# A change to a kernel

A Trainium2 kernel in raw Bass. Each change is traced through the code before it is run; then its result is given, and at the end why.

## The inputs

From the reference program:

~~~python
kernel_name = 'mk_xattn_ffn_d4_seqx_r8_7e9906'
~~~

The reference program's inputs, by name, type and shape:

~~~text
x: float32 [8, 128, 256]
ctx_2048: float32 [8, 128, 256]
L0_xattn_ln_w: float32 [256]
L0_xattn_ln_b: float32 [256]
L0_xattn_wq: float32 [2048, 256]
L0_xattn_wq_scale: float32 []
L0_xattn_q_in_scale: float32 [256]
L0_xattn_wqx: float32 [2048, 256]
L0_xattn_wqx_scale: float32 []
L0_xattn_qx_in_scale: float32 [256]
L0_xattn_wk: float32 [1024, 256]
L0_xattn_wk_scale: float32 []
L0_xattn_k_in_scale: float32 [256]
L0_xattn_wv: float32 [1024, 256]
L0_xattn_wv_scale: float32 []
L0_xattn_v_in_scale: float32 [256]
L0_xattn_w_kv_x: float32 [2048, 256]
L0_xattn_qln_w: float32 [128]
L0_xattn_qln_b: float32 [128]
L0_xattn_kln_w: float32 [128]
L0_xattn_kln_b: float32 [128]
L0_xattn_qxln_w: float32 [128]
L0_xattn_qxln_b: float32 [128]
L0_xattn_kxln_w: float32 [128]
L0_xattn_kxln_b: float32 [128]
L0_xattn_wproj: float32 [256, 4096]
L0_xattn_proj_w_scale: float32 []
L0_xattn_proj_in_scale: float32 []
L0_xattn_proj_smooth: float32 [4096]
L0_ffn_gate_weight: float32 [32, 256]
L0_ffn_gate_up_proj: float32 [32, 192, 256]
L0_ffn_down_proj: float32 [32, 256, 96]
L0_ffn_layer_alpha: float32 []
L1_xattn_q_w: float32 [256, 2048]
L1_xattn_q_b: float32 [2048]
L1_xattn_k_w: float32 [256, 2048]
L1_xattn_k_b: float32 [2048]
L1_xattn_v_w: float32 [256, 2048]
L1_xattn_v_b: float32 [2048]
L1_xattn_ki_w: float32 [256, 2048]
L1_xattn_ki_b: float32 [2048]
L1_xattn_vi_w: float32 [256, 2048]
L1_xattn_vi_b: float32 [2048]
L1_xattn_o_w: float32 [2048, 256]
L1_xattn_o_b: float32 [256]
L1_xattn_nq_s: float32 [2048]
L1_xattn_nkt_s: float32 [2048]
L1_xattn_nki_s: float32 [2048]
L1_ffn_Wr: float32 [256, 8]
L1_ffn_br: float32 [8]
L1_ffn_Wd: float32 [8, 256, 16]
L1_ffn_bd: float32 [8, 16]
L1_ffn_Wu: float32 [8, 16, 256]
L1_ffn_bu: float32 [8, 256]
L2_xattn_Wh: float32 [2, 128, 128]
L2_xattn_wg_w: float32 [256, 256]
L2_xattn_wo_w: float32 [256, 256]
L2_xattn_gn_gamma: float32 [256]
L2_xattn_gn_beta: float32 [256]
L2_ffn_w1: float32 [1024, 256]
L2_ffn_w2: float32 [256, 1024]
L3_xattn_Wq: float32 [256, 2048]
L3_xattn_Wk: float32 [256, 512]
L3_xattn_Wv: float32 [256, 512]
L3_xattn_Wo: float32 [2048, 256]
L3_xattn_q_norm_w: float32 [128]
L3_xattn_k_norm_w: float32 [128]
L3_ffn_gate_w: float32 [8, 256]
L3_ffn_w1: float32 [8, 256, 176]
L3_ffn_w2: float32 [8, 176, 256]
L3_ffn_w3: float32 [8, 256, 176]
L3_ffn_sw1: float32 [256, 176]
L3_ffn_sw2: float32 [176, 256]
L3_ffn_sw3: float32 [256, 176]
~~~

## The kernel

This version passes the check below. Parts that the changes do not touch are left out, as marked.

~~~python
from contextlib import ExitStack, contextmanager
import concourse.bass as bass
import numpy as np
from concourse import mybir
from concourse.alu_op_type import AluOpType as ALU
F32 = mybir.dt.float32
F32R = mybir.dt.float32r
BF16 = mybir.dt.bfloat16
U16 = mybir.dt.uint16
ACT = mybir.ActivationFunctionType
X = mybir.AxisListType.X
P = 128
TILES = 8
# ... lines 14 to 21 left out
ROUND_INT = 1.5 * 2.0 ** 23
# ... lines 23 to 25 left out
    def sb(self, name, shape, dtype=F32):
        return self.ctx.enter_context(self.nc.sbuf_tensor(f"{self.phase}_{name}", [P] + list(shape), dtype))
    def bank(self, name):
        return self.ctx.enter_context(self.nc.psum_tensor(name, [P, BANK], F32))
    def sem(self, name):
        return self.nc.alloc_semaphore(name=name)
# ... lines 32 to 98 left out
class TokenNorm:
    RING = 2
    def __init__(self, mem, res, name, rows, out, banks, eps=1e-5, again=None):
# ... lines 102 to 141 left out
    def scalar(self, a):
        for t in range(TILES):
            a.wait_ge(self.turned, t + 1)
            turned = self.banks[t % self.RING]
            if self.again:
                w, b = self.again
                for c in range(KC):
                    done = a.activation(self.out[:, c, t * P:(t + 1) * P], turned[:, c * P:(c + 1) * P],
                                        ACT.Identity, scale=self.res.col(w, c), bias=self.res.col(b, c))
# ... lines 151 to 164 left out
        self.sem = mem.sem(name)
# ... lines 166 to 171 left out
def layer0_attention(nc, top, res, w, before):
# ... lines 173 to 182 left out
    with phase_memory(nc, "l0a") as mem:
# ... lines 184 to 391 left out
        def _(v):
# ... lines 393 to 402 left out
            for i, (scale, weight) in enumerate((("qx", "wqx"), ("q", "wq"), ("k", "wk"), ("v", "wv"))):
                s = res.col(f"L0_xattn_{scale}_in_scale", 0, KC)
# ... lines 405 to 537 left out
        def _(act):
# ... lines 539 to 542 left out
            for t in range(TILES):
                act.wait_ge(rows_turned, t + 1)
                for c in range(KC):
                    done = act.activation(ln_t[:, c, t * P:(t + 1) * P], proj_bank[t % 2][:, c * P:(c + 1) * P],
                                          ACT.Identity, scale=res.col("L0_xattn_ln_w", c), bias=res.col("L0_xattn_ln_b", c))
                done.then_inc(ln_ready, 1)
            act.wait_ge(scales_ready, 1)
            def high(n):
                kind, u, core = chunk_kind(n)
                cols = slice(u * BANK, (u + 1) * BANK)
                if kind == "v":
                    act.wait_ge(kv_loaded["v"], 32)
                    for c in range(KC):
                        done = act.activation(wv[0][:, c, cols], raw_kv["v"][:, c, cols], ACT.Copy,
                                              scale=in_scale[:, 3, c:c + 1])
# ... lines 558 to 570 left out
            def square(b, n):
                projected.wait(act, projected.at(b, NORMED[n] + 1))
                var_ready.wait(act, b * NN + n)
                act.activation(squares[:, :, 0:P], heads(bank_of(b, NORMED[n])), ACT.Square, scale=float(P) ** -0.5)\
# ... lines 575 to 579 left out
            def keep_turned(b, n):
# ... lines 581 to 583 left out
                if kind == "q":
                    scored.wait(act, scored.at(b, u))
                    act.activation(q_t[:], turn_bank[:], ACT.Identity, scale=q_affine[:, core, 0:1],
                                   bias=q_affine[:, core, 1:2]).then_inc(turned_out.sem, 1)
                else:
                    scored.wait(act, scored.at(b - 1, 2 * u + 2))
                    name = "kln" if core else "kxln"
                    act.activation(k_t[:, u, :], turn_bank[:], ACT.Identity, scale=res.col(f"L0_xattn_{name}_w"),
                                   bias=res.col(f"L0_xattn_{name}_b")).then_inc(turned_out.sem, 1)
            def exponentials(b, a):
# ... lines 594 to 597 left out
                for h in range(HU):
                    done = act.activation(probs[:, a % 2, h * P:(h + 1) * P], score_bank[:, h * P:(h + 1) * P],
                                          ACT.Exp, bias=neg_max[:, a, h:h + 1], accum_out=row_sum[:, a, h:h + 1])
# ... lines 601 to 620 left out
            def scale_probs(b, a):
                inv_ready.wait(act, inv_ready.at(b, a + 1))
                for h in range(HU):
                    pr = probs[:, a % 2, h * P:(h + 1) * P]
                    done = act.activation(pr, pr, ACT.Copy, scale=row_inv[:, a, h:h + 1])
# ... lines 626 to 676 left out
class Gate:
    def __init__(self, mem, res, name, n, weights, norm, bank):
# ... lines 679 to 684 left out
        self.bias = None
# ... lines 686 to 699 left out
    def softmax(self, v, bias=None):
        v.wait_ge(self.logits_made, 1)
        logits = self.view()
        if bias is not None:
            row, number = bias
# ... lines 705 to 759 left out
    PAIRS = [8, 9]
# ... lines 761 to 1045 left out
def layer1_attention(nc, top, res, w, bias, before):
    EPS, PAIR = 1e-6, 2 * P
    PAIRS, GROUPS, NU, NA = TILES // 2, 4, 8, 8
# ... lines 1049 to 1068 left out
    with phase_memory(nc, "l1a") as mem:
# ... lines 1070 to 1097 left out
        ctx_t = bias.ctx_pairs
# ... lines 1099 to 1178 left out
        def _(pe):
            def project(kind, p, u):
# ... lines 1181 to 1184 left out
                if kind == "k" and p == 0 and u == 0:
                    pe.wait_ge(bias.ctx_loaded, 16)
# ... lines 1187 to 1306 left out
        def _(v):
# ... lines 1308 to 1311 left out
            v.wait_ge(bias.loaded, 32)
# ... lines 1313 to 1328 left out
            def keep_values(p, u):
# ... lines 1330 to 1336 left out
                v.tensor_tensor(v_slot(p, g, tt), ring_bank(p, "v", u)[:], bias.rows["v"][:, g * BANK:(g + 1) * BANK],
# ... lines 1338 to 1407 left out
            def add_to_x(period, _):
# ... lines 1409 to 1413 left out
                v.tensor_tensor(xt, xt, bias.rows["o"].unsqueeze(1).broadcast_to([P, 2, D]), ALU.add)
# ... lines 1415 to 1425 left out
        def _(act):
# ... lines 1427 to 1448 left out
            def square_l3_keys(p, t):
                if p == PAIRS:
# ... lines 1451 to 1454 left out
                    act.activation(l3_squares[:, :, 0:P], heads(ring_bank(p, "k3", t)), ACT.Square, scale=SCALE).then_inc(l3_squared.sem, 1)
            def exponentials(period, j):
# ... lines 1457 to 1462 left out
                for h in range(HU):
                    done = act.activation(probs[:, j % 2, h * P:(h + 1) * P], score_bank[j % 2][:, h * P:(h + 1) * P],
                                          ACT.Exp, scale=q_scale[:, p % 2, tt:tt + 1], bias=exp_bias[:, j, h:h + 1],
# ... lines 1466 to 1527 left out
def layer3(nc, top, res, w, out):
# ... lines 1529 to 1549 left out
    with phase_memory(nc, "l3a") as mem:
# ... lines 1551 to 1952 left out
        def _(act):
# ... lines 1954 to 1967 left out
            def exponentials(b, a):
# ... lines 1969 to 1971 left out
                for h in range(HU):
                    done = act.activation(probs[:, a % 2, h * P:(h + 1) * P], score_bank[a % 2][:, h * P:(h + 1) * P],
                                          ACT.Exp, scale=q_scale[:, a, h:h + 1], bias=exp_bias[:, a % 2, h:h + 1],
# ... lines 1975 to 2039 left out
            march(VTS, STEPS, [(attention(query_scale), UNIT), (attention(scale_probs), later(UNIT, 3)),
                               (attention(token_rstd_of), [2]), (once(F_VAR, f_token_rstd), every)])
class TernaryWeights:
    EPS = 1e-5
    def __init__(self, mem, res):
        self.res = res
        self.flat = [res.wa[:, 4096:6144], res.wa[:, 6144:8192]]
        self.ternary = [mem.sb(f"ternary{i}", [2048], BF16) for i in range(2)]
        self.sum = mem.sb("w_sum", [2])
        self.mean = mem.sb("w_mean", [2])
        self.inv_rms = mem.sb("w_inv_rms", [2])
        self.rms = mem.sb("w_rms", [2])
        self.summed = mem.sem("w_summed")
        self.mean_made = mem.sem("w_mean_made")
        self.mean_ready = mem.sem("w_mean_ready")
        self.rms_ready = mem.sem("w_rms_ready")
    def sum_squares(self, act, squares):
        for i, key in enumerate(("l2_w1", "l2_w2")):
            act.wait_ge(self.res.loaded[key], 16)
            if i == 1:
                act.wait_ge(self.summed, 1)
            act.activation(squares, self.flat[i], ACT.Square, accum_out=self.sum[:, i:i + 1]).then_inc(self.summed, 1)
    def add_partitions(self, pe, bank):
        pe.wait_ge(self.summed, 2)
        pe.matmul(bank[:, 0:2], self.res.ones[:], self.sum[:], start=True, stop=True).then_inc(self.mean_made, 1)
    def mean_square(self, v, bank):
        v.wait_ge(self.mean_made, 1)
        v.tensor_scalar(self.mean[:], bank[:, 0:2], 1.0 / (1024 * D), self.EPS, ALU.mult, ALU.max)\
         .then_inc(self.mean_ready, 1)
    def inverse_rms(self, g):
        g.wait_ge(self.mean_ready, 1)
        g.tensor_tensor(self.inv_rms[:], self.mean[:], self.res.minus_half[:, 0:2], ALU.pow).then_inc(self.rms_ready, 1)
    def root(self, v):
        v.wait_ge(self.rms_ready, 1)
        v.reciprocal(self.rms[:], self.inv_rms[:])
    def round(self, eng, scratch, i):
        eng.tensor_scalar(scratch, self.flat[i], self.inv_rms[:, i:i + 1], ROUND_INT, ALU.mult, ALU.add)
        eng.drain()
        eng.tensor_scalar(scratch, scratch, ROUND_INT, 1.0, ALU.subtract, ALU.min)
        eng.drain()
        eng.tensor_scalar(self.ternary[i][:], scratch, -1.0, None, ALU.max)
        eng.drain()
def layer1_adapters_to_layer2(nc, top, res, w, ternary, loads, late_loads):
    E, ANNEALED = 8, 3.0 * (1.0 - 1 / 625)
    GN_EPS = 0.001
    T_EPS, F = 1e-5, 1024
    FC = F // P
    HALVES, HALF, PAIRS, WIDE = 2, 4 * P, TILES // 2, 2 * P
    with phase_memory(nc, "mid") as mem:
        f_xn_t, f_rows = view(res.wb, 0, KC, TILES * P), view(res.wb, 2048, TILES, D)
        relu, hidden, weight_t = (view(res.wb, 5120 + i * 1024, HALVES, HALF) for i in range(3))
        squares = res.wa[:, 8192:10240]
        rows, xn_t = view(res.wa, 16384, TILES, D), view(res.wa, 22528, KC, TILES * P)
        select = mem.sb("select", [P])
        up_bias = mem.sb("up_bias", [D])
        route_bias = mem.sb("route_bias", [E])
        f_var = mem.sb("f_var", [TILES])
        f_rstd = mem.sb("f_rstd", [TILES])
        token_var = mem.sb("token_var", [TILES])
        token_rstd = mem.sb("token_rstd", [TILES])
        q_t = mem.sb("q_t", [2, TILES * P])
        k_t = mem.sb("k_t", [2, TILES * P])
        values = mem.sb("values", [2, TILES * P])
        mask = mem.sb("mask", [2, P])
        mask_floor = mem.sb("mask_floor", [2, P])
        mixed = view(res.wa, 8192, TILES, D)
        gates_t = mem.sb("gates_t", [KC, TILES * P])
        gated_t = mem.sb("gated_t", [2, KC, WIDE])
        stats = mem.sb("stats", [TILES, 6])
        moments = mem.sb("moments", [TILES, 2])
        var = mem.sb("var", [TILES])
        rstd = mem.sb("rstd", [TILES])
        neg_mean = mem.sb("neg_mean", [TILES])
        offset = mem.sb("offset", [TILES])
        in_rows = view(res.wa, 16384, TILES, D)
        in_var = mem.sb("in_var", [TILES])
        in_rstd = mem.sb("in_rstd", [TILES])
        in_max = mem.sb("in_max", [TILES])
        in_inv = mem.sb("in_inv", [TILES])
        in_scale = mem.sb("in_scale", [TILES])
# ... lines 2120 to 2125 stand in the diff
        act_scale = mem.sb("act_scale", [TILES])
        act_q = mem.sb("act_q", [2, F], BF16)
        act_t = mem.sb("act_t", [2, F], BF16)
        small_in = mem.sem("mid_small_in")
        cleared = mem.sem("mid_cleared")
        f_var_ready = mem.sem("mid_f_var_ready")
        f_rstd_ready = mem.sem("mid_f_rstd_ready")
        f_rows_ready = mem.sem("mid_f_rows_ready")
        f_turned = mem.sem("mid_f_turned")
        f_xn_ready = mem.sem("mid_f_xn_ready")
        weight_ready = mem.sem("mid_weight_ready")
        weight_turned = mem.sem("mid_weight_turned")
        weight_t_ready = mem.sem("mid_weight_t_ready")
        down_made = mem.sem("mid_down_made")
        relu_done = mem.sem("mid_relu_done")
        spread = mem.sem("mid_spread")
        hidden_done = mem.sem("mid_hidden_done")
        up_made = mem.sem("mid_up_made")
        f_x_done = mem.sem("mid_f_x_done")
        kv_made = mem.sem("mid_kv_made")
        kv_kept = mem.sem("mid_kv_kept")
        token_var_ready = mem.sem("mid_token_var_ready")
        token_rstd_ready = mem.sem("mid_token_rstd_ready")
        rows_ready = mem.sem("mid_rows_ready")
        rows_turned = mem.sem("mid_rows_turned")
        xn_ready = mem.sem("mid_xn_ready")
        q_made = mem.sem("mid_q_made")
        q_kept = mem.sem("mid_q_kept")
        scored = mem.sem("mid_scored")
        gate_made = mem.sem("mid_gate_made")
        gate_kept = mem.sem("mid_gate_kept")
        mask_ready = mem.sem("mid_mask_ready")
        mix_made = mem.sem("mid_mix_made")
        var_ready = mem.sem("mid_var_ready")
        rstd_ready = mem.sem("mid_rstd_ready")
        mix_normed = mem.sem("mid_mix_normed")
        shifted = mem.sem("mid_shifted")
        gated = mem.sem("mid_gated")
        turned = mem.sem("mid_turned")
        out_made = mem.sem("mid_out_made")
        x_done = mem.sem("mid_x_done")
        weights_rounded = mem.sem("mid_weights_rounded")
        in_var_ready = mem.sem("mid_in_var_ready")
        in_rstd_ready = mem.sem("mid_in_rstd_ready")
        in_q_ready = mem.sem("mid_in_q_ready")
        in_turned = mem.sem("mid_in_turned")
# ... lines 2172 to 2177 stand in the diff
        narrow_made = mem.sem("mid_narrow_made")
        t_x_done = mem.sem("mid_t_x_done")
        w_down, w_up, w_route = (res.place[k] for k in ("l1_f_down", "l1_f_up", "l1_route"))
        w_heads, w_gate, w_out, ctx_t, decays = (res.place["l2_" + k] for k in ("heads", "gate", "out", "ctx_t", "decay"))
        pair_banks, wide_banks, small_bank, up_banks, score_bank = \
            res.banks[0:2], res.banks[2:4], res.banks[4], res.banks[5:7], res.banks[7]
        mix_banks, turn_banks, out_banks = res.banks[0:4], res.banks[5:7], (score_bank, small_bank)
        w1 = ternary.ternary[0][:, :].rearrange("p (c n) -> p c n", n=F)
        w2 = ternary.ternary[1][:, :].rearrange("p (c n) -> p c n", n=D)
        in_bank, act_bank = turn_banks
        kv = [("k", h, half) for h in range(2) for half in range(HALVES)] + \
             [("v", h, half) for half in range(HALVES) for h in range(2)]
        home = {"k": k_t, "v": values}
        gate = Gate(mem, res, "mid_gate", E, w_route, None, small_bank)
        block = mem.ctx.enter_context(nc.Block())
        def kv_bank(n):
            return (*up_banks, *out_banks)[n] if n < 4 else up_banks[n % 2]
        def pair_view(bank):
            return bank[:, :].rearrange("p (i c n) -> p i c n", i=2, c=KC)
        @block.sync
        def _(sp):
            sp.dma_start(select[:], w["l1f_select"]).then_inc(small_in, 16)
            sp.dma_start(up_bias[:], w["l1_f_bu"]).then_inc(small_in, 16)
            sp.dma_start(route_bias[:], w["L1_ffn_br"].broadcast_to([P, E])).then_inc(small_in, 16)
            loads(sp)
            sp.wait_ge(f_x_done, PAIRS)
            late_loads[0](sp)
            sp.wait_ge(weights_rounded, 1)
            late_loads[1](sp)
            sp.wait_ge(x_done, PAIRS)
            late_loads[2](sp)
        @block.tensor
        def _(pe):
            def turn_pair(bank, source, p):
                for i in range(2):
                    for c in range(KC):
                        at = (i * KC + c) * P
                        mm = pe.transpose(bank[:, at:at + P], source[:, 2 * p + i, c * P:(c + 1) * P], res.ident[:])
                return mm
            def f_turn(p):
                pe.wait_ge(f_rows_ready, p + 1)
                if p >= 2:
                    pe.wait_ge(f_xn_ready, p - 1)
                turn_pair(pair_banks[p % 2], f_rows, p).then_inc(f_turned, 1)
            def route(p):
                pe.wait_ge(f_xn_ready, p + 1)
                if p == 0:
                    pe.wait_ge(res.loaded["l1_route"], 16)
                for t in (2 * p, 2 * p + 1):
                    for c in range(KC):
                        mm = pe.matmul(gate.view()[:, t, :], f_xn_t[:, c, t * P:(t + 1) * P], w_route[:, c, :],
                                       start=(c == 0), stop=(c == KC - 1))
                if p == PAIRS - 1:
                    mm.then_inc(gate.logits_made, 1)
            def down(h):
                if h == 0:
                    pe.wait_ge(res.loaded["l1_f_down"], 16)
                for c in range(KC):
                    mm = pe.matmul(wide_banks[h][:], w_down[:, c, :], f_xn_t[:, c, h * HALF:(h + 1) * HALF],
                                   start=(c == 0), stop=(c == KC - 1))
                mm.then_inc(down_made, 1)
            def keys_and_values(n):
                kind, h, half = kv[n]
                if n == 4:
                    pe.wait_ge(f_x_done, PAIRS)
                if n == 2:
                    pe.wait_ge(ternary.mean_ready, 1)
                    pe.wait_ge(gate.shifted, 1)
                if n >= 6:
                    pe.wait_ge(kv_kept, n - 1)
                bank = kv_bank(n)
                if kind == "v":
                    for t in range(4):
                        tile = half * 4 + t
                        mm = pe.matmul(bank[:, t * P:(t + 1) * P], ctx_t[:, h, tile * P:(tile + 1) * P], w_heads[:, h, :],
                                       start=True, stop=True)
                else:
                    mm = pe.matmul(bank[:], w_heads[:, h, :], ctx_t[:, h, half * HALF:(half + 1) * HALF],
                                   start=True, stop=True)
                mm.then_inc(kv_made, 1)
# ... lines 2258 to 2439 left out
            turn(1)
            project_out(0)
            turn(2)
            project_out(1)
            turn(3)
            project_out(2)
            turn_in(0)
            project_out(3)
            wide(0)
            wide(1)
            turn_in(1)
            for t in range(2, TILES + 3):
                if t < TILES:
                    wide(t)
                if t % 2 == 1 and t // 2 + 1 < PAIRS:
                    turn_in(t // 2 + 1)
                if t - 2 < TILES:
                    turn_act(t - 2)
                if t >= 3:
                    narrow(t - 3)
        @block.scalar
        def _(act):
            def pair_home(out, p):
                return out[:, :, p * WIDE:(p + 1) * WIDE].rearrange("p c (i n) -> p i c n", i=2)
            for p in range(PAIRS):
                act.wait_ge(f_turned, p + 1)
                act.activation(pair_home(f_xn_t, p), pair_view(pair_banks[p % 2]), ACT.Copy).then_inc(f_xn_ready, 1)
            def keep_kv(n):
                kind, h, half = kv[n]
                act.wait_ge(kv_made, n + 1)
                act.activation(home[kind][:, h, half * HALF:(half + 1) * HALF], kv_bank(n)[:], ACT.Copy).then_inc(kv_kept, 1)
            gate.scalar(act)
            for h in range(HALVES):
                act.wait_ge(down_made, h + 1)
                act.activation(relu[:, h, :], wide_banks[h][:], ACT.Relu, bias=res.col("L1_ffn_bd")).then_inc(relu_done, 1)
            for n in range(2):
                keep_kv(n)
            for h in range(HALVES):
                act.wait_ge(weight_turned, h + 1)
                act.wait_ge(cleared, 1)
                act.activation(weight_t[0:E, h, :], pair_banks[h][0:E, :], ACT.Copy).then_inc(weight_t_ready, 1)
            ternary.sum_squares(act, squares)
            def keep_rows(p):
                act.wait_ge(rows_turned, p + 1)
                act.activation(pair_home(xn_t, p), pair_view(pair_banks[p % 2]), ACT.Copy).then_inc(xn_ready, 1)
            def keep_queries(p):
                act.wait_ge(q_made, p + 1)
                act.activation(q_t[:, :, p * WIDE:(p + 1) * WIDE],
                               wide_banks[p % 2][:, :].rearrange("p (h n) -> p h n", h=2), ACT.Copy).then_inc(q_kept, 1)
            def keep_gates(p):
                act.wait_ge(gate_made, p + 1)
                act.activation(gates_t[:, :, p * WIDE:(p + 1) * WIDE],
                               small_bank[:, :].rearrange("p (c n) -> p c n", c=KC), ACT.Relu).then_inc(gate_kept, 1)
            def norm_mix(p):
                act.wait_ge(rstd_ready, p + 1)
                for i in range(2):
                    t = 2 * p + i
                    done = act.activation(mixed[:, t, :], mix_banks[p][:, i * D:(i + 1) * D], ACT.Identity,
                                          bias=offset[:, t:t + 1], scale=rstd[:, t:t + 1])
                done.then_inc(mix_normed, 1)
            def shift(p):
                act.wait_ge(turned, p + 1)
                if p >= 2:
                    act.wait_ge(out_made, p - 1)
                for c in range(KC):
                    done = act.activation(gated_t[:, p % 2, c, :], turn_banks[p % 2][:, c * WIDE:(c + 1) * WIDE], ACT.Identity,
                                          bias=res.col("L2_xattn_gn_beta", c), scale=res.col("L2_xattn_gn_gamma", c))
                done.then_inc(shifted, 1)
            def keep_in(p):
                act.wait_ge(in_turned, p + 1)
                if p >= 2:
                    act.wait_ge(wide_made, 2 * p - 2)
                act.activation(in_t[:, p % 2, :, :].rearrange("p i n -> p (i n)"), in_bank[:, :].bitcast(BF16)[:, 0:2 * D],
                               ACT.Copy).then_inc(in_t_ready, 1)
            def gelu(t):
                act.wait_ge(wide_made, t + 1)
                act.wait_ge(in_q_ready, t // 2 + 1)
                if t >= 2:
                    act.wait_ge(act_q_ready, t - 1)
                for n in range(2):
# ... lines 2520 to 2525 stand in the diff
                    act.wait_ge(narrow_made, t - 1)
                act.activation(act_t[:, t % 2, :], act_bank[:, :].bitcast(BF16), ACT.Copy).then_inc(act_t_ready, 1)
            keep_rows(0)
            keep_kv(2)
            keep_kv(3)
            keep_queries(0)
            keep_gates(0)
            keep_rows(1)
            keep_rows(2)
            keep_queries(1)
            keep_gates(1)
            keep_rows(3)
            keep_kv(4)
            keep_queries(2)
            keep_gates(2)
            keep_queries(3)
            keep_kv(5)
            keep_gates(3)
            keep_kv(6)
            keep_kv(7)
            norm_mix(0)
            for p in range(PAIRS):
                if p + 1 < PAIRS:
                    norm_mix(p + 1)
# ... lines 2550 to 2563 stand in the diff
                for t in (2 * p, 2 * p + 1):
                    done = v.tensor_scalar(out[:, t, :], res.x[:, t, :], res.moments[:, t, 0:1], scale[:, t:t + 1],
                                           ALU.subtract, ALU.mult)
                return done
            def add_pair(p):
                v.wait_ge(up_made, p + 1)
                xt = res.x[:, 2 * p:2 * p + 2, :].rearrange("p a n -> p (a n)")
                v.tensor_tensor(xt, xt, up_banks[p % 2][:], ALU.add).then_inc(f_x_done, 1)
                token_moments(v, res, res.x, [2 * p, 2 * p + 1])
                pair = slice(2 * p, 2 * p + 2)
                v.tensor_scalar(token_var[:, pair], res.moments[:, pair, 1], 1e-5, None, ALU.add).then_inc(token_var_ready, 1)
            def token_rows(p):
                v.wait_ge(token_rstd_ready, p + 1)
                row_pair(rows, token_rstd, p).then_inc(rows_ready, 1)
            v.drain()
            v.tensor_scalar(f_var[:], res.moments[:, :, 1], 1e-5, None, ALU.add).then_inc(f_var_ready, 1)
            for p in range(PAIRS):
                v.wait_ge(f_rstd_ready, p // 2 + 1)
                row_pair(f_rows, f_rstd, p).then_inc(f_rows_ready, 1)
            v.wait_ge(small_in, 48)
            gate.softmax(v, bias=(route_bias[:], ANNEALED))
            chosen = gate.top_two(v)
            gate.share(v, chosen, chosen)
            v.engine_nop().then_inc(weight_ready, 1)
            for h in range(HALVES):
                v.wait_ge(relu_done, h + 1)
                v.wait_ge(spread, h + 1)
                v.tensor_tensor(hidden[:, h, :], relu[:, h, :], pair_banks[h][:], ALU.mult).then_inc(hidden_done, 1)
            for p in range(PAIRS + 1):
                if p < PAIRS:
                    add_pair(p)
                if p >= 1:
                    token_rows(p - 1)
                if p == 1:
                    ternary.mean_square(v, score_bank)
            ternary.root(v)
            ternary.round(v, squares, 0)
            ternary.round(v, squares, 1)
            v.engine_nop().then_inc(weights_rounded, 1)
            v.wait_ge(res.loaded["l2_decay"], 16)
            v.wait_ge(scored, 1)
            v.tensor_tensor(mask[:].rearrange("p h s -> p (h s)"), score_bank[:, 0:2 * P],
                            decays.rearrange("p h s -> p (h s)"), ALU.mult)
            v.drain()
            v.tensor_scalar(mask_floor[:], mask[:], 1.0, None, ALU.max)
            v.drain()
            v.scalar_tensor_tensor(mask[:], mask[:], -1.0, mask_floor[:], ALU.mult, ALU.max).then_inc(mask_ready, 1)
            def mix_moments(p):
                tiles = (2 * p, 2 * p + 1)
                v.wait_ge(mix_made, p + 1)
                for t in tiles:
                    v.bn_stats(stats[:, t, :], mix_banks[p][:, (t % 2) * D:(t % 2 + 1) * D])
                v.drain()
                for t in tiles:
                    v.bn_aggr(moments[:, t, :], stats[:, t, :])
                v.drain()
                v.tensor_scalar(neg_mean[:, 2 * p:2 * p + 2], moments[:, 2 * p:2 * p + 2, 0], -1.0, None, ALU.mult)
                v.tensor_scalar(var[:, 2 * p:2 * p + 2], moments[:, 2 * p:2 * p + 2, 1], GN_EPS, None,
                                ALU.add).then_inc(var_ready, 1)
            def open_gate(p):
                v.wait_ge(shifted, p + 1)
                v.tensor_tensor(gated_t[:, p % 2, :, :], gated_t[:, p % 2, :, :], gates_t[:, :, p * WIDE:(p + 1) * WIDE],
                                ALU.mult).then_inc(gated, 1)
            def add_to_x(p):
                v.wait_ge(out_made, p + 1)
                xt = res.x[:, 2 * p:2 * p + 2, :].rearrange("p a n -> p (a n)")
                v.tensor_tensor(xt, xt, out_banks[p % 2][:], ALU.add).then_inc(x_done, 1)
                token_moments(v, res, res.x, [2 * p, 2 * p + 1])
                pair = slice(2 * p, 2 * p + 2)
                v.tensor_scalar(in_var[:, pair], res.moments[:, pair, 1], T_EPS, None, ALU.add).then_inc(in_var_ready, 1)
            def round_in(p):
                pair, tiles = slice(2 * p, 2 * p + 2), (2 * p, 2 * p + 1)
                v.wait_ge(in_rstd_ready, p + 1)
                row_pair(in_rows, in_rstd, p)
                v.drain()
                v.tensor_reduce(in_max[:, pair], in_rows[:, pair, :], X, ALU.max, apply_absolute_value=True)
                v.drain()
                v.tensor_scalar(in_max[:, pair], in_max[:, pair], T_EPS, None, ALU.max)
                v.drain()
                v.reciprocal(in_inv[:, pair], in_max[:, pair])
                v.tensor_scalar(in_scale[:, pair], in_max[:, pair], 1.0 / 127.0, ternary.rms[:, 0:1], ALU.mult, ALU.mult)
                v.drain()
                v.tensor_scalar(in_inv[:, pair], in_inv[:, pair], 127.0, None, ALU.mult)
                v.drain()
                for t in tiles:
                    v.tensor_scalar(in_round[:, t % 2, :], in_rows[:, t, :], in_inv[:, t:t + 1], ROUND_INT, ALU.mult, ALU.add)
                v.drain()
# ... lines 2651 to 2657 stand in the diff
                v.drain()
                v.tensor_scalar(act_max[:, t:t + 1], act_max[:, t:t + 1], T_EPS, None, ALU.max)
                v.drain()
# ... lines 2661 to 2670 stand in the diff
            def add_narrow(t):
                v.wait_ge(narrow_made, t + 1)
                v.scalar_tensor_tensor(res.x[:, t, :], out_banks[t % 2][:, 0:D], act_scale[:, t:t + 1], res.x[:, t, :],
                                       ALU.mult, ALU.add).then_inc(t_x_done, 1)
            for p in range(PAIRS):
                mix_moments(p)
            v.wait_ge(gate_kept, PAIRS)
            open_gate(0)
            open_gate(1)
            add_to_x(0)
            open_gate(2)
            add_to_x(1)
            round_in(0)
            open_gate(3)
# ... lines 2685 to 2703 stand in the diff
                g.wait_ge(token_var_ready, p + 1)
                g.tensor_tensor(token_rstd[:, pair], token_var[:, pair], res.minus_half[:, pair], ALU.pow)\
                 .then_inc(token_rstd_ready, 1)
            ternary.inverse_rms(g)
            for p in range(PAIRS):
                pair = slice(2 * p, 2 * p + 2)
                g.wait_ge(var_ready, p + 1)
                g.tensor_tensor(rstd[:, pair], var[:, pair], res.minus_half[:, pair], ALU.pow)
                g.drain()
                g.tensor_tensor(offset[:, pair], neg_mean[:, pair], rstd[:, pair], ALU.mult)\
                 .then_inc(rstd_ready, 1)
            for p in range(PAIRS):
                pair = slice(2 * p, 2 * p + 2)
                g.wait_ge(in_var_ready, p + 1)
                g.tensor_tensor(in_rstd[:, pair], in_var[:, pair], res.minus_half[:, pair], ALU.pow).then_inc(in_rstd_ready, 1)
PLACES = {
    "l0_e_gate": ("b", 0, (KC, 3072)), "l0_route": ("b", 6144, (KC, 32)),
    "l0_e_up": ("a", 0, (KC, 3072)), "l0_e_down": ("a", 6144, (24, D)),
    "l1_w_q": ("a", 12288, (KC, 2048)), "l1_w_k": ("a", 16384, (KC, 2048)), "l1_w_v": ("a", 20480, (KC, 2048)),
    "l1_w_o": ("b", 0, (16, D)),
    "l1_f_down": ("b", 4096, (KC, P)), "l1_f_up": ("b", 4352, (1, D)), "l1_route": ("b", 4608, (KC, 8)),
    "l2_heads": ("a", 0, (2, P)), "l2_gate": ("a", 256, (KC, D)), "l2_out": ("a", 768, (KC, D)),
    "l2_ctx_t": ("a", 1280, (KC, 1024)), "l2_decay": ("a", 3328, (2, P)),
    "l2_w1": ("a", 4096, (KC, 1024)), "l2_w2": ("a", 6144, (8, D)),
    "l3_w_k": ("a", 16384, (KC, 512)), "l3_w_v": ("a", 17408, (KC, 512)),
    "l3_w_q": ("a", 0, (KC, 2048)), "l3_w_o": ("a", 4096, (16, D)),
    "l3_e_gate": ("b", 0, (KC, 1584)), "l3_e_up": ("b", 3168, (KC, 1584)), "l3_route": ("b", 6336, (KC, 8)),
    "l3_e_down": ("a", 8192, (13, D)),
}
def place_all(res, region):
    part = res.wa if region == "a" else res.wb
    res.place.update({n: view(part, start, *shape) for n, (r, start, shape) in PLACES.items() if r == region})
def loader(res, w, *names):
    def issue(sp):
        for n in names:
            sp.dma_start(res.place[n], w[n]).then_inc(res.loaded[n], 16)
    return issue
def build(nc, w, out, phases):
    with ExitStack() as ctx:
        top = Memory(nc, ctx)
        res = Resident(top)
        res.loaded = {n: top.sem(n + "_loaded") for n in PLACES}
        res.place = {}
        place_all(res, "b")
        if phases >= 1:
            layer0_attention(nc, top, res, w, loader(res, w, "l0_e_gate", "l0_route"))
        res.wa = top.sb("weights_a", [24576])
        place_all(res, "a")
        res.l3_keys, res.l3_values = view(res.wa, 12288, TILES, BANK), view(res.wa, 18432, TILES, BANK)
        with ExitStack() as two_phases:
            bias = BiasRows(Memory(nc, two_phases))
            def early_loads(sp):
                loader(res, w, "l0_e_down", "l1_w_q", "l1_w_k", "l1_w_v")(sp)
                bias.load(sp, w)
            if phases >= 2:
                layer0_experts(nc, top, res, w, early_loads)
            if phases >= 3:
                layer1_attention(nc, top, res, w, bias,
                                 loader(res, w, "l1_w_o", "l1_f_down", "l1_f_up", "l1_route"))
        with ExitStack() as three_phases:
            ternary = TernaryWeights(Memory(nc, three_phases), res)
            if phases >= 5:
                layer1_adapters_to_layer2(nc, top, res, w, ternary,
                                          loader(res, w, "l2_heads", "l2_ctx_t", "l2_w1", "l2_w2", "l2_gate", "l2_decay", "l2_out"),
                                          [loader(res, w, *names) for names in (("l3_e_gate", "l3_e_up"), ("l3_w_o",),
                                                                                ("l3_w_q", "l3_route", "l3_e_down"))])
        if phases >= 7:
            layer3(nc, top, res, w, out)
def by_partition(matrix):
    short = -matrix.shape[0] % P
    if short:
        matrix = np.concatenate([matrix, np.zeros((short, matrix.shape[1]), matrix.dtype)])
    return matrix.reshape(-1, P, matrix.shape[1]).transpose(1, 0, 2)
def pad_rows(matrix):
    return np.concatenate([matrix, np.zeros((P - matrix.shape[0], matrix.shape[1]), matrix.dtype)])
def selector(n, width):
    return np.tile(np.repeat(np.eye(n, dtype=np.float32), width, axis=1), (3, 1))
def lay_out(i):
    a = {}
    a["x"] = i["x"].transpose(1, 0, 2)
# ... lines 2784 to 2849 left out
~~~

## The check

Each version is built for the chip and then run in the instruction-level simulator with its race detector on. The run must end, and the outputs must be finite and agree with the reference within bounds. A version can fail by a data race, a semaphore race, a deadlock, NaN or inf, wrong values, a read of memory that it has not written, or a refusal by the build. The simulator fills memory that was never written with NaN and refuses most reads of bytes that still belong to an earlier tile.

## Change 1, to the kernel above

~~~diff
--- before.py
+++ after.py
@@ -2120,6 +2120,7 @@
         in_round = mem.sb("in_round", [2, D])
         in_q = mem.sb("in_q", [2, 2, D], BF16)
         in_t = mem.sb("in_t", [2, 2, D], BF16)
+        magic = mem.sb("magic", [1])
         act_rows = view(res.wa, 22528, 2, F)
         act_max = mem.sb("act_max", [TILES])
         act_inv = mem.sb("act_inv", [TILES])
@@ -2172,6 +2173,8 @@
         in_t_ready = mem.sem("mid_in_t_ready")
         wide_made = mem.sem("mid_wide_made")
         gelu_done = mem.sem("mid_gelu_done")
+        act_inv_ready = mem.sem("mid_act_inv_ready")
+        act_scaled = mem.sem("mid_act_scaled")
         act_q_ready = mem.sem("mid_act_q_ready")
         act_turned = mem.sem("mid_act_turned")
         act_t_ready = mem.sem("mid_act_t_ready")
@@ -2520,6 +2523,10 @@
                     done = act.activation(act_rows[:, t % 2, n * BANK:(n + 1) * BANK], mix_banks[2 * (t % 2) + n][:], ACT.Gelu,
                                           scale=in_scale[:, t:t + 1])
                 done.then_inc(gelu_done, 1)
+            def scale_act(t):
+                act.wait_ge(act_inv_ready, t + 1)
+                act.activation(act_rows[:, t % 2, :], act_rows[:, t % 2, :], ACT.Identity, bias=magic[:],
+                               scale=act_inv[:, t:t + 1]).then_inc(act_scaled, 1)
             def keep_act(t):
                 act.wait_ge(act_turned, t + 1)
                 if t >= 2:
@@ -2550,14 +2557,17 @@
                 shift(p)
             keep_in(0)
             gelu(0)
+            keep_in(1)
             gelu(1)
-            keep_in(1)
-            for t in range(2, TILES + 2):
+            for t in range(TILES + 1):
                 if t < TILES:
-                    gelu(t)
-                if t % 2 == 1 and t // 2 + 1 < PAIRS:
-                    keep_in(t // 2 + 1)
-                keep_act(t - 2)
+                    scale_act(t)
+                if 2 <= t + 2 < TILES:
+                    gelu(t + 2)
+                if t % 2 == 0 and 2 <= t // 2 + 2 < PAIRS:
+                    keep_in(t // 2 + 2)
+                if t >= 1:
+                    keep_act(t - 1)
         @block.vector
         def _(v):
             def row_pair(out, scale, p):
@@ -2651,7 +2661,7 @@
                 if p >= 2:
                     v.wait_ge(in_turned, p - 1)
                 v.tensor_scalar(in_q[:, p % 2, :, :], in_round[:], ROUND_INT, 127.0, ALU.subtract, ALU.min).then_inc(in_q_ready, 1)
-            def round_act(t):
+            def scale_of_act(t):
                 v.wait_ge(gelu_done, t + 1)
                 a = act_rows[:, t % 2, :]
                 v.tensor_reduce(act_max[:, t:t + 1], a, X, ALU.max, apply_absolute_value=True)
@@ -2661,10 +2671,10 @@
                 v.reciprocal(act_inv[:, t:t + 1], act_max[:, t:t + 1])
                 v.tensor_scalar(act_scale[:, t:t + 1], act_max[:, t:t + 1], 1.0 / 127.0, ternary.rms[:, 1:2], ALU.mult, ALU.mult)
                 v.drain()
-                v.tensor_scalar(act_inv[:, t:t + 1], act_inv[:, t:t + 1], 127.0, None, ALU.mult)
-                v.drain()
-                v.tensor_scalar(a, a, act_inv[:, t:t + 1], ROUND_INT, ALU.mult, ALU.add)
-                v.drain()
+                v.tensor_scalar(act_inv[:, t:t + 1], act_inv[:, t:t + 1], 127.0, None, ALU.mult).then_inc(act_inv_ready, 1)
+            def finish_act(t):
+                a = act_rows[:, t % 2, :]
+                v.wait_ge(act_scaled, t + 1)
                 if t >= 2:
                     v.wait_ge(act_turned, t - 1)
                 v.tensor_scalar(act_q[:, t % 2, :], a, ROUND_INT, 127.0, ALU.subtract, ALU.min).then_inc(act_q_ready, 1)
@@ -2685,19 +2695,22 @@
             add_to_x(2)
             round_in(1)
             add_to_x(3)
-            for t in range(TILES + 2):
+            for t in range(TILES + 3):
                 if t < TILES:
-                    round_act(t)
-                if t % 2 == 1 and t // 2 + 2 < PAIRS:
+                    scale_of_act(t)
+                if 1 <= t <= TILES:
+                    finish_act(t - 1)
+                if t % 2 == 0 and t // 2 + 2 < PAIRS:
                     round_in(t // 2 + 2)
-                if t >= 2:
-                    add_narrow(t - 2)
+                if t >= 3:
+                    add_narrow(t - 3)
         @block.gpsimd
         def _(g):
             g.wait_ge(f_var_ready, 1)
             for h in range(HALVES):
                 half = slice(4 * h, 4 * h + 4)
                 g.tensor_tensor(f_rstd[:, half], f_var[:, half], res.minus_half[:, half], ALU.pow).then_inc(f_rstd_ready, 1)
+            g.memset(magic[:], ROUND_INT)
             g.memset(weight_t.rearrange("p h n -> p (h n)"), 0.0).then_inc(cleared, 1)
             for p in range(PAIRS):
                 pair = slice(2 * p, 2 * p + 2)
~~~

### Trace

1. The hunks in order.
 - A new SBUF tile `magic`, [128, 1] fp32.
 - New semaphores `act_inv_ready` and `act_scaled`.
 - A new ACT function `scale_act(t)`: in place on `act_rows[:, t % 2, :]`, with bias `magic`, scale `act_inv[:, t]` and an increment of `act_scaled`.
 - The ACT tail order: `keep_in(1)` now stands before `gelu(1)`. The loop is t = 0..8 with `scale_act(t)`, `gelu(t+2)`, `keep_in(t//2+2)` at even t, `keep_act(t-1)`.
 - DVE `round_act` is split into `scale_of_act` (ends with `act_inv_ready`) and `finish_act` (waits `act_scaled`, writes `act_q`).
 - The DVE loop is t = 0..10, with `round_in` at even t and `add_narrow(t-3)`.
 - GpSimd gains `g.memset(magic[:], ROUND_INT)` ahead of the `weight_t` memset. The PE program is not in the diff.

2. Is `magic` written before ACT reads it? GpSimd writes it, then the `weight_t` memset increments `cleared`. ACT does `act.wait_ge(cleared, 1)` before copying `weight_t`, long before `scale_act(0)`. The Trainium skill's GPSIMD page says each core starts N+1 only after its own share of N, and an instruction completes when all eight cores are done. The later memset's increment therefore covers the earlier one. ACT has the value 1.5·2^23, exact in fp32.

3. Is the ACT operation legal and equal in value? `Identity` with a [P, 1] scale and bias is already used in `norm_mix`. The ScalarE page describes the affine as one fused multiply-add with a single rounding. The DVE form rounded after the multiply and again after the add, so only near-ties can differ, by one integer step. After it comes the same `ROUND_INT` subtract and min 127. No large value change follows.

4. Are the `act_rows` and `act_inv` handoffs ordered? DVE reads `a` in `tensor_reduce`, and a drain and later DVE instructions precede the `act_inv_ready` increment; ACT waits t+1 on it. `finish_act(t)` waits `act_scaled` t+1. `gelu(t+2)` rewrites slot t % 2 after `act.wait_ge(act_q_ready, t - 1)` with its own argument, which for `gelu(t+2)` is t+1, meaning `finish_act(t)` is done. ACT reads `act_rows` that ACT wrote in `gelu(t)`: `gelu_done` t+1 was met by DVE before `act_inv_ready`, which ACT waits on, so that chain closes it.

5. `act_scale` is written in `scale_of_act(t)` and read in `add_narrow(t)`, three trips later, with drains between in `scale_of_act(t+1)`. For t = 7 the read is at loop trip 10. `finish_act(7)`, the wait on `narrow_made` 8 and the chain through `act_inv_ready` and `act_q_ready` lie between.

6. Now progress. The printed PE order is: `turn_in(0)`, `project_out(3)`, `wide(0)`, `wide(1)`, `turn_in(1)`. Then:
 - t=2: `wide(2)`, `turn_act(0)`
 - t=3: `wide(3)`, `turn_in(2)`, `turn_act(1)`, `narrow(0)`
 - t=4: `wide(4)`, `turn_act(2)`, `narrow(1)`
 - t=5: `wide(5)`, `turn_in(3)`, `turn_act(3)`, `narrow(2)`.
 The bodies of these functions are left out; their names, buffers and the counters other engines wait on are printed.

7. The ACT order after the change is: `keep_in(0)`, `gelu(0)`, `keep_in(1)`, `gelu(1)`. Then:
 - t=0: `scale_act(0)`, `gelu(2)`, `keep_in(2)`
 - t=1: `scale_act(1)`, `gelu(3)`, `keep_act(0)`
 - t=2: `scale_act(2)`, `gelu(4)`, `keep_in(3)`, `keep_act(1)`.
 The DVE order is:
 - t=0: `scale_of_act(0)`, `round_in(2)`
 - t=1: `scale_of_act(1)`, `finish_act(0)`
 - t=2: `scale_of_act(2)`, `finish_act(1)`, `round_in(3)`
 - t=3: `scale_of_act(3)`, `finish_act(2)`, `add_narrow(0)`.

8. First trips. Does `keep_in(1)` before `gelu(1)` block? It needs `in_turned` 2, from `turn_in(1)`, which follows only `wide(0)` and `wide(1)` and needs `round_in(1)`, issued before the DVE loop. No block. ACT t=0: `scale_act(0)` needs `act_inv_ready` 1, available after `gelu(0)`. `gelu(2)` needs `wide_made` 3 and `act_q_ready` 1. The second comes from DVE t=1 after `gelu_done` 2 and `act_scaled` 1, both present; `round_in(2)` needs only `in_turned` 1. `keep_in(2)` needs `in_turned` 3. PE reaches `turn_in(2)` after `turn_act(0)` (`act_q_ready` 1) and `wide(3)`, so this trip advances.

9. ACT t=1: `scale_act(1)` has `act_inv_ready` 2. `gelu(3)` needs `act_q_ready` 2: DVE t=2 gets `gelu_done` 3 from `gelu(2)`, then `act_scaled` 2, and delivers. `keep_act(0)` needs `act_turned` 1, delivered; `act_t_ready` becomes 1. PE finishes `turn_act(1)` and `narrow(0)`.

10. ACT t=2: `scale_act(2)` has `act_inv_ready` 3. `gelu(4)` needs `wide_made` 5, the first instruction of PE t=4, whose input came from `keep_in(2)`, and `act_q_ready` 3 from DVE t=3. Both arrive. Next comes `keep_in(3)`, with `act.wait_ge(in_turned, p + 1)`, that is 4. The fourth in-turn is PE's `turn_in(3)`, at PE t=5.

11. Can PE reach `turn_in(3)` while ACT stands in `keep_in(3)`? PE must first pass `turn_act(2)` and `narrow(1)` at t=4. `narrow(1)` consumes `act_t` slot 1, which only `keep_act(1)` writes, raising `act_t_ready` to 2. `keep_act(1)` stands after `keep_in(3)` in the same ACT stream. `turn_act(2)` also overwrites the single `act_bank`, which `keep_act(1)` must first empty. ACT waits for PE and PE waits for ACT.

12. Did the previous order have the same cycle? There ACT ran `gelu(2)`, `keep_act(0)`; `gelu(3)`, `keep_in(2)`, `keep_act(1)`; `gelu(4)`, `keep_act(2)`; `gelu(5)`, `keep_in(3)`, `keep_act(3)`. `keep_act(1)` and `keep_act(2)` preceded `keep_in(3)`, matching PE. The new loop moved `keep_in(3)` ahead of both. The wait line inside `narrow` is left out, but `act_t_ready` is the counter that `keep_act` raises for its consumer, and without such a wait the earlier version would race on `act_t`.

13. DVE cannot break the cycle: at t=3 it can finish `add_narrow(0)`, and at t=4 `scale_of_act(4)` and `finish_act(3)`, which then stops on `act_scaled` 4 behind the blocked ACT. DVE never raises `act_t_ready` or `in_turned`.

14. Weighing: the new memory handoffs close, and rounding moves only near-ties. The cycle `keep_in(3)` → `turn_in(3)` → `narrow(1)` → `keep_act(1)` → `keep_in(3)` does not depend on timing. The forecast is a hang, met before any output is written.

Verdict before the run: it deadlocks (chance of passing: 4 in 100).

### Result

The version deadlocked.

~~~text
DeadlockException: Deadlock detected!
simulate(): machine quiescent with 21 timeline(s) still parked — deadlock:
  Core 0: ACT waits for PE, PE waits for ACT.
  Core 0: ACT is stuck at I-12964 (EventSemaphore, just before kernel.py:2515): mid_in_turned (Sem174) is 3 and must be >= 4. PE I-12709 (Matmult, kernel.py:2364) would add 1, but comes 26 instructions after I-12680, where PE is stuck.
  Core 0: PE is stuck at I-12680 (Matmult, kernel.py:2385): mid_act_t_ready (Sem182) is 1 and must be >=
~~~

## Trying a fix

Steps 10 and 11 found this fault. ACT's `mid_in_turned`, 3 against 4, is the wait in `keep_in(3)`; PE's `mid_act_t_ready`, 1 with its bound cut off, lacks `keep_act(1)`. Calling `keep_act(t - 1)` before `keep_in` in each trip supplies it.

~~~diff
--- before.py
+++ after.py
@@ -2565,8 +2565,8 @@
                 if 2 <= t + 2 < TILES:
                     gelu(t + 2)
+                if t >= 1:
+                    keep_act(t - 1)
                 if t % 2 == 0 and 2 <= t // 2 + 2 < PAIRS:
                     keep_in(t // 2 + 2)
-                if t >= 1:
-                    keep_act(t - 1)
         @block.vector
         def _(v):
~~~

`keep_act(1)` needs only `turn_act(1)`, so `act_t_ready` reaches 2 and PE can pass `turn_act(2)` and `narrow(1)` to `turn_in(3)`. `round_in(3)` needs nothing later from ACT. Trip 0 is unchanged, and `keep_in(3)` still precedes `gelu(6)`. Later trips trace through to `keep_act(7)` and `add_narrow(7)`. Waits in left-out PE bodies and the singly rounded affine remain risks; both look small. Chance of passing: 88 in 100.

The patched version passed the check.

The run confirms that trip order was the fault; nothing was run on a chip. The patch cures it: ACT empties the turned activations before it waits for the last input turn. It keeps the whole change and gives up only the place of `keep_in(3)` ahead of `keep_act(1)`, which could not run. PE's `turn_in(3)` could instead move ahead of `turn_act(2)`; that is untried and rests on left-out bodies.

## Why change 1 failed

The deciding rule is that a wait holds back everything later on its engine. The Trainium skill's "PSUM — Partial Sum Buffer" page calls the ScalarE queue strict FIFO and says matmuls start in program order. Before the change both `keep_act(1)` and `keep_act(2)` stood ahead of `keep_in(3)`, in agreement with PE's order. A chip would hang too (not run).

The trace in hindsight. The forecast of the trace was right, and steps 10 and 11 decided it.

Step 11 says "slot 1, which only `keep_act(1)` writes". By `act_t[:, t % 2, :]`, `keep_act` of 1, 3, 5 and 7 all write slot 1; it is the second increment that only `keep_act(1)` gives.

Step 8 says `turn_in(1)` "follows only `wide(0)` and `wide(1)`". PE also issues `turn_in(0)` and `project_out(3)` before it; no block results. Step 8 also says `round_in(2)` "needs only `in_turned` 1", but it waits on `in_rstd_ready` 3 too, and its list for `gelu(2)` leaves out `in_q_ready` 2. `add_to_x(2)` and `round_in(1)`, both ahead of the DVE loop, lead to these, so nothing blocks there.

Steps 11, 12 and 14 infer PE's wait from left-out bodies. Step 14 puts it in `narrow(1)`; it may stand in `turn_act(2)` instead, which comes first and refills the single `act_bank`. The printed lines do not show which, and the cycle is the same either way. The result settles that PE does wait on `act_t_ready`. The failing version never reached the later trips; the patched version ran them and passed.

To carry over. When the order of calls on one engine is changed in a software pipeline, write the peer engine's unchanged order beside it and check that no call waits for a peer step which needs a call now placed later, or which stands behind a peer step that needs one, as `turn_in(3)` stood behind `turn_act(2)` and `narrow(1)`.
